# A change to a kernel

A Trainium2 kernel in raw Bass. Each change is traced through the code before it is run; then its result is given, and at the end why.

## The inputs

The reference program's inputs, by name, type and shape:

~~~text
L0_attn_x: float32 [4, 1024, 128]
L0_attn_W_qkv_v: float32 [32, 128]
L0_attn_W_qkv_u: float32 [384, 32]
L0_attn_W_o_v: float32 [32, 128]
L0_attn_W_o_u: float32 [128, 32]
L0_ffn_gate_w1: float32 [128, 128]
L0_ffn_gate_b1: float32 [128]
L0_ffn_gate_w2: float32 [8, 128]
L0_ffn_gate_b2: float32 [8]
L0_ffn_W1: float32 [512, 128]
L0_ffn_b1: float32 [512]
L0_ffn_W2: float32 [128, 512]
L0_ffn_b2: float32 [128]
L0_ffn_TW1: float32 [8, 512, 128]
L0_ffn_Tb1: float32 [8, 512]
L0_ffn_TW2: float32 [8, 128, 512]
L0_ffn_Tb2: float32 [8, 128]
L1_attn_Wq: float32 [128, 128]
L1_attn_Wk: float32 [128, 128]
L1_attn_Wv: float32 [128, 128]
L1_ffn_Wqkv: float32 [6, 128, 3072]
L1_ffn_q_scale: float32 [6, 64]
L1_ffn_k_scale: float32 [6, 64]
L1_ffn_Wo: float32 [6, 1024, 128]
L1_ffn_ln_g: float32 [6, 128]
L1_ffn_ln_b: float32 [6, 128]
L1_ffn_W1: float32 [6, 128, 682]
L1_ffn_b1: float32 [6, 682]
L1_ffn_W2: float32 [6, 341, 128]
L1_ffn_b2: float32 [6, 128]
~~~

## The kernel

This version passes the check below. Parts that the changes do not touch are left out, as marked.

~~~python
from contextlib import ExitStack
import concourse.bass as bass
import numpy as np
from concourse import mybir
F32 = mybir.dt.float32
BF16 = mybir.dt.bfloat16
ALU = mybir.AluOpType
ACT = mybir.ActivationFunctionType
AX_X = mybir.AxisListType.X
P = 128
BATCH, SEQ, DIM = 4, 1024, 128
TOKENS = BATCH * SEQ
# ... lines 13 to 16 left out
HEADS = 16
HD = DIM // HEADS
RANK = 32
FF, EXPERTS = 512, 8
DEPTH, DH, WIN = 6, 64, 32
INNER = HEADS * DH
# ... lines 23 to 32 left out
FIRST = 1
def ds(start, n):
    return bass.ds(start, n)
# ... lines 36 to 51 left out
    nc.tensor.matmul(stat[:, 1, :], ones[:, :], sq[:, :], start=True, stop=True).then_inc(ln["var"], 1)
# ... lines 53 to 65 left out
def build(nc, A, out_dram):
    with ExitStack() as whole:
        def keep(name, shape, dt=F32):
            return whole.enter_context(nc.sbuf_tensor(name, shape, dt))
        XT = keep("XT", [P, TOKENS])
        X0 = 0
        ident = keep("ident", [P, P])
        ones = keep("ones", [P, P])
        eps = keep("eps", [P, 1])
# ... lines 75 to 88 left out
        with ExitStack() as ctx:
            vals = ctx.enter_context(nc.sbuf_tensor("a1_vals", [P, TILES, HEADS, HD + 1], F32))
            attn = ctx.enter_context(nc.sbuf_tensor("a1_attn", [P, TILES, DIM], F32))
# ... lines 92 to 95 left out
        with ExitStack() as ctx:
            vals = ctx.enter_context(nc.sbuf_tensor("a2_vals", [P, TILES, HEADS, HD + 1], F32))
            attn = ctx.enter_context(nc.sbuf_tensor("a2_attn", [P, TILES, DIM], F32))
# ... lines 99 to 101 left out
        XS = keep("XS", [P, BATCH * (SEQ + 1)])
        windowed(nc, A, XT, ident, ones, eps, XS)
        last_norm(nc, XT, XS, ones, eps, out_dram)
def project(nc, A, tag, XT, X0, vals, q_parts, k_parts, low_rank):
    with ExitStack() as ctx:
        def sb(name, shape, dt=F32):
            return ctx.enter_context(nc.sbuf_tensor(f"{tag}p_{name}", shape, dt))
# ... lines 109 to 113 left out
        part = sb("part", [P, 2, 3, CH], BF16)
# ... lines 115 to 122 left out
        with nc.Block() as block:
            @block.sync
            def _(sp):
# ... lines 126 to 132 left out
                for c in range(CHUNKS):
                    b, col = c // 2, c % 2 * CH
# ... lines 135 to 191 left out
def attention(nc, A, tag, vals, attn, q_parts, k_parts, ident, causal):
    with ExitStack() as ctx:
        def sb(name, shape, dt=F32):
            return ctx.enter_context(nc.sbuf_tensor(f"{tag}_{name}", shape, dt))
# ... lines 196 to 229 left out
        v_ready, consts, cast, zeroed = sem("v_ready"), sem("consts", 0), sem("cast"), sem("zeroed")
# ... lines 231 to 438 left out
def finish(nc, A, tag, XT, X0, attn, ident, ones, eps, low_rank):
    with ExitStack() as ctx:
        def sb(name, shape, dt=F32):
            return ctx.enter_context(nc.sbuf_tensor(f"{tag}f_{name}", shape, dt))
# ... lines 443 to 503 left out
def expert_ffn(nc, A, XT, X0, ones, eps):
    WC = 2 * FF + FF // P + 1
    B1, B2 = 2 * FF, 2 * FF + FF // P
    with ExitStack() as ctx:
        def sb(name, shape, dt=F32):
            return ctx.enter_context(nc.sbuf_tensor(f"ffn_{name}", shape, dt))
# ... lines 510 to 518 left out
        hid = sb("hid", [P, CH])
# ... lines 520 to 522 left out
        gate = sb("gate", [P, EXPERTS])
# ... lines 524 to 535 left out
        with nc.Block() as block:
# ... lines 537 to 576 left out
            def _(act):
                act.wait_ge(weights, 96)
                with act.Fori(0, BATCH) as b:
# ... lines 580 to 585 left out
                    for half in range(2):
                        for f in range(4):
                            act.wait_ge(u_done, b * 8 + (half * 4 + f + 1) + FIRST)
                            act.wait_ge(y_done, b * 2 + half + FIRST)
                            nc.scalar.activation(u[:, f, :], p_u[:, f % 2, :], ACT.Gelu_apprx_tanh,
                                                 bias=merged[:, B1 + f:B1 + f + 1]).then_inc(u_kept, 1)
# ... lines 592 to 621 left out
def windowed(nc, A, XT, ident, ones, eps, XS):
    PAIR = 2 * P
    PPL = TOKENS // PAIR
    PPB = SEQ // PAIR
    PAIRS = DEPTH * PPL
# ... lines 627 to 629 left out
    with ExitStack() as ctx:
        def sb(name, shape, dt=F32):
            return ctx.enter_context(nc.sbuf_tensor(f"w_{name}", shape, dt))
        sem = semaphores(nc, ctx, "w")
        wk = sb("wk", [P, INNER])
        wq = sb("wq", [P, INNER])
        wv = sb("wv", [P, INNER])
        wo = sb("wo", [P, INNER // P, DIM])
# ... lines 638 to 643 stand in the diff
        tabk = sb("tabk", [P, 2, PAIR])
        notfirst = sb("notfirst", [P, PPB])
        center = sb("center", [P, P])
        headsum = sb("headsum", [P, 2, WIN])
        headcast = sb("headcast", [P, 8, P], BF16)
        maskb = sb("maskb", [P, PPB, CH], BF16)
        identb = sb("identb", [P, P], BF16)
        xg = sb("xg", [P, PAIR])
# ... lines 652 to 658 left out
        nrm = sb("nrm", [P, 4, HEADS])
# ... lines 660 to 666 left out
        rkb = sb("rkb", [P, PAIR], BF16)
# ... lines 668 to 672 left out
        probs = sb("probs", [P, 4, 2, QH, 2 * WIN])
        probsT = sb("probsT", [P, 4, 2, QH, 2, WIN])
# ... lines 675 to 681 stand in the diff
        rsh = sb("rsh", [P, PAIR])
        gl = sb("gl", [P, 3, PAIR])
        hid = sb("hid", [P, 3, PAIR])
        p_a = ctx.enter_context(nc.psum_tensor("w_pa", [P, 4, CH], F32))
        p_r = [ctx.enter_context(nc.psum_tensor(f"w_pr{j}", [P, 2, PAIR], F32)) for j in range(3)]
        p_c = ctx.enter_context(nc.psum_tensor("w_pc", [P, 2, PAIR], F32))
# ... lines 688 to 695 left out
        FFN = (("g", 0, 0, 0), ("g", 1, 0, 1), ("g", 2, 1, 0), ("a", 2, 1, 1), ("a", 0, 2, 0), ("a", 1, 2, 1))
        def s_of(g):
            return p_a[:, g, :].rearrange("p (t c j) -> p t c j", t=2, c=QH)
        def o_of(w):
# ... lines 700 to 709 stand in the diff
            *(f"{k}{j}" for k in ("rk", "kt") for j in range(4)),
            *(f"unit{u}" for u in range(8)), *(f"read{u}" for u in range(8)), *(f"sin{u}" for u in range(8)), *(f"sq{u}" for u in range(8)),
            *(f"add{u}" for u in range(8)), *(f"v{k}" for k in range(4)), *(f"vk{k}" for k in range(4)),
            *(f"{k}{g}" for k in ("mx", "nm", "ex", "den", "rden", "pn", "pt") for g in range(4)))})
        S["x2"] = sem("x2", FIRST + PPL)
        def col(m):
            return m % PPL * PAIR + m % PPL // PPB
        with nc.Block() as block:
            @block.sync
            def _(sp):
                sp.dma_start(rot[:, :, :], A["c_rot"]).then_inc(S["consts"], 16)
                sp.dma_start(ksum[:, :, :], A["c_wmask"]).then_inc(S["consts"], 16)
                sp.dma_start(qT[:, 0:4, :], A["c_headcast"]).then_inc(S["consts"], 16)
                sp.dma_start(headsum[:, :, :], A["c_headsum"]).then_inc(S["consts"], 16)
                for dst, name in ((notfirst, "c_notfirst"), (center, "c_center"), (scales, "w_scales")):
                    sp.dma_start(dst[:, :], A[name]).then_inc(S["consts"], 16)
                def load_k(l):
                    sp.dma_start(wk[:, :], A["w_k"][l]).then_inc(S["wk"], 16)
                def load_q(l):
                    sp.dma_start(wq[:, :], A["w_q"][l]).then_inc(S["wq"], 16)
                def load_v(l):
                    sp.dma_start(wv[:, :], A["w_v"][l]).then_inc(S["wv"], 16)
                def load_o(l):
                    sp.dma_start(wo[:, :, :], A["w_o"][l]).then_inc(S["wo"], 16)
                def load_1(l):
                    sp.dma_start(w1[:, :], A["w_1"][l]).then_inc(S["w1"], 16)
# ... lines 736 to 741 stand in the diff
                def shift_v(m):
                    sp.wait_ge(S["vk1"], m + 1 + FIRST)
                    sp.dma_start(Vp[WIN:P, 0, :], V[0:P - WIN, 0, :]).then_inc(S["vshift"], 16)
# ... lines 745 to 751 stand in the diff
                    carry_v(m0)
                    shift_v(m0)
# ... lines 754 to 769 stand in the diff
                        sp.wait_ge(S["unit7"], m0 + PPL + FIRST)
                        load_q(l + 1)
                    carry_v(m0 + PPL - 1)
                    shift_v(m0 + PPL - 1)
                    if l + 1 < DEPTH:
                        sp.wait_ge(S["v3"], m0 + PPL + FIRST)
                        load_v(l + 1)
            @block.gpsimd
            def _(pool):
# ... lines 779 to 785 stand in the diff
                    lo = m % PPB * PAIR
                    at = m // PPL * 4 + 2 * a
                    nc.gpsimd.tensor_tensor(
                        tab[:, :, :], rot[:, 2 * a:2 * a + 2, ds(lo, PAIR)],
                        scales[:, ds(at, 2)].unsqueeze(2).broadcast_to([P, 2, PAIR]), ALU.mult).then_inc(S[done], 1)
                def table_q(m):
                    pool.wait_ge(S["sin7"], m + FIRST)
                    pool.wait_ge(S["read7"], m + FIRST)
                    table(tabq, 0, m, "tabq")
                def table_k(m):
                    pool.wait_ge(S["sin3"], m + FIRST)
                    pool.wait_ge(S["read3"], m + FIRST)
                    table(tabk, 1, m, "tabk")
                def rotate(u, m):
# ... lines 800 to 809 left out
                    nc.gpsimd.tensor_tensor((ksum if u < 4 else qT)[:, b:b + 2, :], cosb[:, u % 4, :, :],
                                            sinb[:, u % 4, :, :], ALU.add).then_inc(S[f"add{u}"], 1)
                def copy_x(m):
                    pool.wait_ge(S["x2"], m + 1 + FIRST)
                    pool.wait_ge(S["v3"], m + FIRST)
                    nc.gpsimd.tensor_copy(xg[:, :], XS[:, ds(col(m), PAIR)]).then_inc(S["xg"], 1)
                def carry_k(m):
                    pool.wait_ge(S["scored"], m + FIRST)
                    nc.gpsimd.tensor_tensor(
                        kT[:, :, 0:WIN], kT[:, :, PAIR:PAIR + WIN],
                        notfirst[:, ds(m % PPB, 1)].unsqueeze(2).broadcast_to([P, 8, WIN]),
                        ALU.mult).then_inc(S["kcarry"], 1)
                def scale_probs(g, m):
                    pool.wait_ge(S[f"rden{g}"], m + 1 + FIRST)
# ... lines 824 to 830 stand in the diff
                            rotate(u, n)
                    if attend:
                        for g in ORDER:
                            scale_probs(g, n - 1)
                    if early:
                        table_q(n + 1)
                        copy_x(n + 1)
                        for u in range(4):
                            rotate(u, n + 1)
                        if more:
                            table_k(n + 2)
                table_k(0)
                table_q(0)
                pool.wait_ge(S["xs"], 4 + FIRST)
                copy_x(0)
# ... lines 846 to 858 stand in the diff
                    if u < 4:
                        w = wk
                        if u == 0:
                            pe.wait_ge(S["x2"], m + 1 + FIRST)
                            pe.wait_ge(S["wk"], m // PPL * 16 + 16)
                        pe.wait_ge(*((S[f"vk{u + 1}"], m + FIRST) if u < 3 else (S["sq0"], m + 1 + FIRST)))
                    else:
                        w = wq
                        if u == 4:
                            pe.wait_ge(S["wq"], m // PPL * 16 + 16)
# ... lines 869 to 874 left out
                def norms(m):
                    pe.wait_ge(S["sq7"], m + 1 + FIRST)
                    for a in (1, 0):
                        for j in range(2):
                            for c in range(QH):
                                u = 4 * (1 - a) + 2 * j + c // 2
                                mm = nc.tensor.matmul(N2_BANK[32 * c:32 * c + 32, a, :], headsum[:, j, :],
                                                      sq[:, u, c % 2, :], start=j == 0, stop=j == 1,
                                                      skip_group_check=True)
                    mm.then_inc(S["n2"], 1)
                def turn_norms(m):
                    pe.wait_ge(S["n2c"], m + 1 + FIRST)
                    pe.wait_ge(S["sq6"], m + 1 + FIRST)
                    for a in range(2):
                        for t in range(2):
# ... lines 890 to 898 stand in the diff
                        mm = nc.tensor.transpose(p_c[:, 0, t * P:(t + 1) * P],
                                                 three[:, t, :, :].rearrange("p a h -> p (a h)"), ident[:, :])
                    mm.then_inc(S["kturned"], 1)
                def spread_norms(m, after_ffn):
                    pe.wait_ge(S["rkb"], m + 1 + FIRST)
                    for k in range(4):
# ... lines 905 to 911 stand in the diff
                            mm = nc.tensor.matmul(RK_BANK[k][:, j, :], headcast[:, 2 * k + j, :],
                                                  rkb[:, :], start=True, stop=True)
                        mm.then_inc(S[f"rk{k}"], 1)
                def project_v(m):
                    pe.wait_ge(S["xg"], m + 1 + FIRST)
                    pe.wait_ge(S["wv"], m // PPL * 16 + 16)
                    for k in range(4):
# ... lines 919 to 923 left out
                        nc.tensor.matmul(V_BANK[k][:, :, :].rearrange("p a b -> p (a b)"), xg[:, t * P:(t + 1) * P],
# ... lines 925 to 946 left out
                def values(m):
# ... lines 948 to 964 left out
                                                skip_group_check=True)
                    mm.then_inc(S["valued"], 1)
# ... lines 967 to 973 stand in the diff
                        mm = nc.tensor.matmul(p_c[:, 0, :], wo[:, p, :], oT[:, p, :, :].rearrange("p t q -> p (t q)"),
                                              start=p == 0, stop=p == HEADS // 2 - 1)
# ... lines 976 to 993 stand in the diff
                                pe.wait_ge(S[("gl01", "hid2", "hid")[bank]], m + FIRST)
# ... lines 995 to 1041 stand in the diff
                pe.wait_ge(S["cleared"], 1 + FIRST)
                pe.wait_ge(S["cast"], 1 + FIRST)
                pe.wait_ge(S["cast2"], 1 + FIRST)
# ... lines 1045 to 1058 stand in the diff
                def square(u, m):
                    act.wait_ge(S[f"read{u}"], m + 1 + FIRST)
                    if u == 0:
                        act.wait_ge(S["n2"], m + FIRST)
                    nc.scalar.square(sq[:, u, :, :], UNIT_BANK[u][:, :, :]).then_inc(S[f"sq{u}"], 1)
                def exps(g, t, m):
# ... lines 1065 to 1067 left out
                    for c in range(QH):
                        op = nc.scalar.activation(probs[:, g, t, c, :], s_of(g)[:, t, c, :], ACT.Exp,
                                                  bias=nm[:, g, t, c:c + 1],
# ... lines 1071 to 1073 left out
                def keep_norms(m):
                    act.wait_ge(S["n2"], m + 1 + FIRST)
                    act.wait_ge(S["nturned"], m + FIRST)
                    nc.scalar.copy(n2[:, :, :], N2_BANK[:, :, :]).then_inc(S["n2c"], 1)
                def norm_root(m):
                    act.wait_ge(S["nrm"], m + 1 + FIRST)
                    act.wait_ge(S["rn"], m + FIRST)
                    nc.scalar.activation(rn0[:, :, :], nrm[:, :, :], ACT.Ln).then_inc(S["lnn"], 1)
                    act.wait_ge(S["lnn"], m + 1 + FIRST)
                    nc.scalar.activation(rn0[:, :, :], rn0[:, :, :], ACT.Exp, scale=-0.5).then_inc(S["rn0"], 1)
                def square_x(m):
                    act.wait_ge(S["xc"], m + 1 + FIRST)
                    nc.scalar.square(xsq[:, :], xc[:, :]).then_inc(S["xsq"], 1)
# ... lines 1087 to 1093 stand in the diff
                    nc.scalar.preload_act_table(ACT.Gelu)
                    act.wait_ge(S["vecs"], m // PPL * 16 + 16)
                    act.wait_ge(S["hid"], m + FIRST)
                    for k in range(3):
                        act.wait_ge(S["f1" if k == 2 else "f0"], m + 1 + FIRST)
                        n = KCH[k][1] - KCH[k][0]
                        op = nc.scalar.activation(gl[0:n, k, :], F_BANK[k // 2][0:n, k % 2, :], ACT.Gelu,
                                                  bias=vecs[0:n, 7 + k:8 + k])
                        if k:
                            op.then_inc(S[("gl01", "gl")[k - 1]], 1)
                def keep_out(m):
                    act.wait_ge(S["valued"], m + 1 + FIRST)
# ... lines 1106 to 1109 left out
                def keep_v(m):
                    for k in range(4):
                        act.wait_ge(S[f"v{k}"], m + 1 + FIRST)
                        if k == 0:
                            act.wait_ge(S["valued"], m + FIRST)
                        if k == 2:
# ... lines 1116 to 1122 stand in the diff
                    if late:
                        square(4, n)
                    if attend:
                        exps(2, 0, n - 1)
                    if late:
                        square(5, n)
                    if attend:
                        exps(2, 1, n - 1)
                    if late:
                        square(6, n)
# ... lines 1133 to 1153 stand in the diff
                        keep_v(n)
# ... lines 1155 to 1173 stand in the diff
                nc.vector.memset(XS[0:64, :].rearrange("p (b s) -> p b s", s=BCOLS)[:, :, SEQ:BCOLS], 0.0)
                for b in range(BATCH):
                    nc.vector.tensor_copy(XS[0:64, b * BCOLS:b * BCOLS + SEQ], XT[0:64, b * SEQ:(b + 1) * SEQ])
                    nc.vector.tensor_copy(XS[64:128, b * BCOLS + 1:(b + 1) * BCOLS],
                                          XT[64:128, b * SEQ:(b + 1) * SEQ]).then_inc(S["xs"], 1)
                nc.vector.tensor_copy(identb[:, :], ident[:, :]).then_inc(S["cast"], 1)
                dve.wait_ge(S["consts"], 7 * 16)
                nc.vector.tensor_copy(headcast[:, :, :].rearrange("p a f -> p (a f)"),
                                      qT[:, 0:4, :].rearrange("p a f -> p (a f)"))
                nc.vector.tensor_copy(maskb[:, :, :].rearrange("p a f -> p (a f)"),
                                      ksum[:, :, :].rearrange("p a f -> p (a f)")).then_inc(S["cast2"], 1)
                dve.wait_ge(S["cast2"], 1 + FIRST)
                dve.wait_ge(S["cleared"], 1 + FIRST)
# ... lines 1187 to 1196 left out
                def maximum(g, m):
# ... lines 1198 to 1204 left out
                    nc.vector.scalar_tensor_tensor(
                        nm[:, g, :, :].rearrange("p t c -> p (t c)"), mx[:, g, :], -1.0,
                        scale_of(g).rearrange("p t c -> p (t c)"), ALU.mult, ALU.mult).then_inc(S[f"nm{g}"], 1)
# ... lines 1208 to 1214 left out
                def turn_probs(g, m):
                    dve.wait_ge(S[f"pn{g}"], m + 1 + FIRST)
                    dve.wait_ge(S["valued"], m + FIRST)
# ... lines 1218 to 1242 stand in the diff
                                                   ALU.mult).then_inc(S["rsh"], 1)
                    dve.wait_ge(S["xr"], m + 1 + FIRST)
                    dve.wait_ge(S["rsh"], m + 1 + FIRST)
# ... lines 1246 to 1252 stand in the diff
                    dve.wait_ge(S["rn0"], m + FIRST)
                    src = T_BANK[:, :, :].rearrange("p a (t c r) -> p (a t) c r", t=2, c=QH)[:, :, :, 0:4]
                    nc.vector.tensor_scalar(nrm[:, :, :].rearrange("p a (c r) -> p a c r", c=QH), src, 1e-24, None,
                                            ALU.max).then_inc(S["nrm"], 1)
                def norm_newton(m):
                    dve.wait_ge(S["rn0"], m + 1 + FIRST)
                    nc.vector.tensor_tensor(rnh[:, :, :], nrm[:, :, :], rn0[:, :, :], ALU.mult).then_inc(S["rna"], 1)
                    dve.wait_ge(S["rna"], m + 1 + FIRST)
                    nc.vector.scalar_tensor_tensor(rnh[:, :, :], rnh[:, :, :], -0.5, rn0[:, :, :], ALU.mult,
                                                   ALU.mult).then_inc(S["rnh"], 1)
                    dve.wait_ge(S["rnh"], m + 1 + FIRST)
                    nc.vector.scalar_tensor_tensor(rn[:, :, :], rnh[:, :, :], 1.5, rn0[:, :, :], ALU.add,
                                                   ALU.mult).then_inc(S["rn"], 1)
# ... lines 1266 to 1281 left out
                    nc.vector.tensor_copy(rkb[:, :], p_c[:, 0, :]).then_inc(S["rkb"], 1)
                def scale_k(m):
                    for k in range(4):
# ... lines 1285 to 1289 left out
                        nc.vector.tensor_tensor(kT[:, b, WIN:WIN + PAIR], ksum[:, b, :], RK_BANK[k][:, :, :],
                                                ALU.mult).then_inc(S[f"kt{k}"], 1)
# ... lines 1292 to 1295 left out
                def gate(m):
                    dve.wait_ge(S["out"], m + FIRST)
                    for k in (2, 0, 1):
                        dve.wait_ge(S["f2" if k < 2 else "f1"], m + 1 + FIRST)
                        dve.wait_ge(S["gl"], m + 1 + FIRST)
                        n = KCH[k][1] - KCH[k][0]
                        bank, at = (1, 1) if k == 2 else (2, k)
                        op = nc.vector.scalar_tensor_tensor(hid[0:n, k, :], F_BANK[bank][0:n, at, :],
# ... lines 1304 to 1342 stand in the diff
                    if late:
                        keep_scale(n)
                    if attend:
                        turn_probs(1, n - 1)
# ... lines 1347 to 1371 stand in the diff
            return ctx.enter_context(nc.sbuf_tensor(f"last_{name}", shape, dt))
        sem = semaphores(nc, ctx, "last")
        resid, sq, sd = sb("resid", [P, CH]), sb("sq", [P, CH]), sb("sd", [P, CH])
        stat = ctx.enter_context(nc.psum_tensor("last_stat", [P, 2, CH], F32))
        ln = {k: sem(f"ln_{k}") for k in ("resid", "mean", "sq", "var", "sd", "inv", "cent", "out")}
# ... lines 1377 to 1403 left out
def shape_constants():
# ... lines 1405 to 1410 left out
    before = np.where(c[None, :] < r[:, None], f32(-1e30), f32(0))
# ... lines 1412 to 1418 left out
    notfirst = np.ones((P, pairs), f32)
    notfirst[:, 0] = 0
    center = (ident - f32(1.0 / DIM)).astype(f32)
# ... lines 1422 to 1446 left out
def layout(i):
# ... lines 1448 to 1458 left out
    w2 = np.zeros((DEPTH, 3 * P, DIM), np.float32)
# ... lines 1460 to 1491 left out
def kernel(**inputs):
# ... lines 1493 to 1497 left out
    A = {k[3:]: nc.dram_tensor(k, v.shape, mybir.dt.from_np(v.dtype), kind="ExternalInput").ap()
# ... lines 1499 to 1503 left out
~~~

## The check

Each version is built for the chip and then run in the instruction-level simulator with its race detector on. The run must end, and the outputs must be finite and agree with the reference within bounds. A version can fail by a data race, a semaphore race, a deadlock, NaN or inf, wrong values, a read of memory that it has not written, or a refusal by the build. The simulator fills memory that was never written with NaN and refuses most reads of bytes that still belong to an earlier tile. The race detector takes semaphore waits and drains, with what follows from them, as order. Queue order serves between TensorE's matmuls and transposes, except in the row-tile case below; on another engine it does not order a compute instruction's write after an earlier compute instruction's read, whatever the distance. It also counts as data races, when nothing orders them, two engines on one PSUM bank and 32-partition quadrant, reads included; two matmuls from different row tiles of one tiling mode into one bank and quadrant; and two Pool instructions in which different Q7 cores both read or both write the same 16 partitions, the cores being counted from each operand's start partition. A wait on an engine's compute instruction covers its earlier compute instructions. Most reads of SBUF or PSUM bytes last written under another tensor's name are refused, padding included.

## Change 1, to the kernel above

~~~diff
--- before.py
+++ after.py
@@ -638,6 +638,7 @@
         w1 = sb("w1", [P, 2 * DI])
         w2 = sb("w2", [P, 3, DIM])
         vecs = sb("vecs", [P, 10])
+        vecn = sb("vecn", [P, 2])
         scales = sb("scales", [P, DEPTH * 4])
         rot = sb("rot", [P, 4, SEQ])
         tabq = sb("tabq", [P, 2, PAIR])
@@ -675,7 +676,7 @@
         V = sb("V", [P, 2, INNER])
         Vp = sb("Vp", [P, 2, INNER])
         oT = sb("oT", [P, HEADS // 2, 2, P])
-        x1 = sb("x1", [P, PAIR + 1])
+        xo = sb("xo", [P, PAIR])
         xc = sb("xc", [P, PAIR])
         xsq = sb("xsq", [P, PAIR])
         rs0 = sb("rs0", [P, PAIR])
@@ -700,10 +701,10 @@
             return p_a[:, w, :].rearrange("p (b t q) -> p b t q", b=HEADS // 2, t=2)
         def scale_of(g):
             return rqs[:, :, :, g % 2 * 2 + g // 2]
-        LOADS = ("consts", "wk", "wq", "wv", "wo", "w1", "w2", "vecs", "vcarry", "vshift")
+        LOADS = ("consts", "wk", "wq", "wv", "wo", "w1", "w2", "vecs", "vecn", "vcarry", "vshift")
         S = {k: sem(k, 0) for k in LOADS}
         S.update({k: sem(k) for k in (
-            "cleared", "cast", "cast2", "xs", "tabq", "tabk", "xg", "kcarry", "scored", "valued", "y", "x1p", "x1",
+            "cleared", "cast", "cast2", "xs", "tabq", "tabk", "xg", "kcarry", "scored", "valued", "y", "x1",
             "cx", "xc", "xsq", "var", "lnv", "rs0", "rsv", "rsh", "xr", "xn1", "xn", "f0", "f1", "f2", "gl01",
             "gl", "hid2", "hid", "out", "rqs", "ok", "n2", "n2c", "nturned", "nrm", "lnn", "rn0", "rna", "rnh",
             "rn", "hi", "rest", "mid", "three", "kturned", "rkb",
@@ -736,6 +737,8 @@
                 def load_2(l):
                     sp.dma_start(w2[:, :, :], A["w_2"][l]).then_inc(S["w2"], 16)
                     sp.dma_start(vecs[:, :], A["w_vecs"][l]).then_inc(S["vecs"], 16)
+                def load_n(l):
+                    sp.dma_start(vecn[:, :], A["w_vecs"][l][:, 0:2]).then_inc(S["vecn"], 16)
                 def carry_v(m):
                     sp.wait_ge(S["valued"], m + FIRST)
                     sp.dma_start(Vp[0:WIN, 0, :], V[P - WIN:P, 1, :]).then_inc(S["vcarry"], 16)
@@ -745,7 +748,7 @@
                     sp.dma_start(Vp[0:WIN, 1, :], V[P - WIN:P, 0, :]).then_inc(S["vshift"], 16)
                     sp.wait_ge(S["vk3"], m + 1 + FIRST)
                     sp.dma_start(Vp[WIN:P, 1, :], V[0:P - WIN, 1, :]).then_inc(S["vshift"], 16)
-                load_k(0), load_q(0), load_v(0), load_o(0), load_1(0), load_2(0)
+                load_k(0), load_q(0), load_v(0), load_o(0), load_1(0), load_2(0), load_n(0)
                 sp.wait_ge(S["cleared"], 1 + FIRST)
                 for l in range(DEPTH):
                     m0 = l * PPL
@@ -754,16 +757,21 @@
                     if l:
                         sp.wait_ge(S["y"], m0 + FIRST)
                         load_o(l)
-                        sp.wait_ge(S["f2"], m0 + FIRST)
-                        load_1(l)
                     carry_v(m0 + 1)
                     shift_v(m0 + 1)
                     if l:
+                        sp.wait_ge(S["xn"], m0 + FIRST)
+                        load_n(l)
+                        sp.wait_ge(S["f2"], m0 + FIRST)
+                        load_1(l)
+                    carry_v(m0 + 2)
+                    shift_v(m0 + 2)
+                    if l:
                         sp.wait_ge(S["x2"], m0 + PPL + FIRST)
                         load_2(l)
-                    with sp.Fori(0, PPL - 3) as i:
-                        carry_v(i + (m0 + 2))
-                        shift_v(i + (m0 + 2))
+                    with sp.Fori(0, PPL - 4) as i:
+                        carry_v(i + (m0 + 3))
+                        shift_v(i + (m0 + 3))
                     if l + 1 < DEPTH:
                         sp.wait_ge(S["unit3"], m0 + PPL + FIRST)
                         load_k(l + 1)
@@ -779,7 +787,6 @@
                 for tile in (V, Vp):
                     nc.gpsimd.memset(tile[:, :, :], 0.0)
                 nc.gpsimd.memset(three[:, :, :, :], 0.0)
-                nc.gpsimd.memset(x1[:, :], 0.0)
                 nc.gpsimd.memset(kT[:, :, :], 0.0).then_inc(S["cleared"], 1)
                 pool.wait_ge(S["consts"], 7 * 16)
                 def table(tab, a, m, done):
@@ -824,7 +831,7 @@
                     p = probs[:, g, :, :, :].rearrange("p t c j -> p (t c) j")
                     nc.gpsimd.tensor_tensor(p, p, rden[:, g, :].unsqueeze(2).broadcast_to([P, 2 * QH, 2 * WIN]),
                                             ALU.mult).then_inc(S[f"pn{g}"], 1)
-                def turn(n, attend, finish, late, early, more=True):
+                def turn(n, attend, late, early, more=True):
                     if late:
                         carry_k(n)
                         for u in range(4, 8):
@@ -846,13 +853,14 @@
                 for u in range(4):
                     rotate(u, 0)
                 table_k(1)
-                turn(0, False, False, True, True)
-                turn(1, True, False, True, True)
-                with nc.Fori(0, PAIRS - 4, engines=bass.OrderedEngineSet([pool.engine]), hint_back_edge=True) as i:
-                    turn(i + 2, True, True, True, True)
-                turn(PAIRS - 2, True, True, True, True, more=False)
-                turn(PAIRS - 1, True, True, True, False)
-                turn(PAIRS, True, True, False, False)
+                turn(0, False, True, True)
+                turn(1, True, True, True)
+                turn(2, True, True, True)
+                with nc.Fori(0, PAIRS - 5, engines=bass.OrderedEngineSet([pool.engine]), hint_back_edge=True) as i:
+                    turn(i + 3, True, True, True)
+                turn(PAIRS - 2, True, True, True, more=False)
+                turn(PAIRS - 1, True, True, False)
+                turn(PAIRS, True, False, False)
             @block.tensor
             def _(pe):
                 def unit(u, m):
@@ -890,9 +898,9 @@
                             mm = nc.tensor.transpose(T_BANK[:, a, t * P:(t + 1) * P], n2[:, a, t * P:(t + 1) * P],
                                                      ident[:, :])
                     mm.then_inc(S["nturned"], 1)
-                def turn_back(m, after_ffn):
+                def turn_back(m, mixing):
                     pe.wait_ge(S["three"], m + 1 + FIRST)
-                    if after_ffn:
+                    if mixing:
                         pe.wait_ge(S["rsv"], m - 1 + FIRST)
                     pe.wait_ge(S["rkb"], m + FIRST)
                     for t in range(2):
@@ -905,7 +913,7 @@
                         if k == 3:
                             pe.wait_ge(S["kt0"], m + 1 + FIRST)
                         elif after_ffn:
-                            pe.wait_ge(S[("gl01", "hid2", "hid")[k]], m - 1 + FIRST)
+                            pe.wait_ge(S[("gl01", "hid2", "hid")[k]], m - 2 + FIRST)
                         else:
                             pe.wait_ge(S[("sq7", "n2c", "nrm")[k]], m + 1 + FIRST)
                         for j in range(2):
@@ -967,7 +975,8 @@
                 def mix(m, has_next):
                     pe.wait_ge(S["wo"], m // PPL * 16 + 16)
                     pe.wait_ge(S["ok"], m + 1 + FIRST)
-                    pe.wait_ge(S["x2"], m + PPL + FIRST)
+                    pe.wait_ge(S["x1"], m + FIRST)
+                    pe.wait_ge(S["x2"], m + (PPL - 1) + FIRST)
                     if has_next:
                         pe.wait_ge(S["rkb"], m + 2 + FIRST)
                     for p in range(HEADS // 2):
@@ -976,18 +985,19 @@
                     mm.then_inc(S["y"], 1)
                 def centre(m):
                     pe.wait_ge(S["x1"], m + 1 + FIRST)
-                    nc.tensor.matmul(p_c[:, 1, :], center[:, :], x1[:, 0:PAIR], start=True,
+                    nc.tensor.matmul(p_c[:, 1, :], center[:, :], XS[:, ds(col(m), PAIR)], start=True,
                                      stop=True).then_inc(S["cx"], 1)
                 def variance(m):
                     pe.wait_ge(S["xsq"], m + 1 + FIRST)
-                    nc.tensor.matmul(p_c[:, 0, :], ones[:, :], xsq[:, :], start=True, stop=True).then_inc(S["var"], 1)
-                def ffn_in(m, late, attend):
-                    pe.wait_ge(S["w1"], m // PPL * 16 + 16)
-                    pe.wait_ge(S["xn"], m + 1 + FIRST)
-                    for what, k, bank, at in FFN:
+                    nc.tensor.matmul(p_c[:, 1, :], ones[:, :], xsq[:, :], start=True, stop=True).then_inc(S["var"], 1)
+                def ffn_in(m, part, late, attend):
+                    if part == 0:
+                        pe.wait_ge(S["w1"], m // PPL * 16 + 16)
+                        pe.wait_ge(S["xn"], m + 1 + FIRST)
+                    for what, k, bank, at in FFN[3 * part:3 * part + 3]:
                         if at == 0:
                             if late:
-                                pe.wait_ge(S[("sq7", "n2c", "nrm")[bank]], m + 3 + FIRST)
+                                pe.wait_ge(S[("sq7", "n2c", "nrm")[bank]], m + 4 + FIRST)
                             elif attend:
                                 pe.wait_ge(S[("vk2", "vk3", "vk1")[bank]], PAIRS + FIRST)
                             else:
@@ -995,47 +1005,50 @@
                         lo, hi = KCH[k]
                         off = DI if what == "g" else 0
                         mm = nc.tensor.matmul(F_BANK[bank][0:hi - lo, at, :], w1[:, off + lo:off + hi],
-                                              xc[:, :], start=True, stop=True)
+                                              xo[:, :], start=True, stop=True)
                         if at == 1:
                             mm.then_inc(S[f"f{bank}"], 1)
-                def ffn_out(m, late):
+                def ffn_out(m, late, mixing):
                     pe.wait_ge(S["w2"], m // PPL * 16 + 16)
                     pe.wait_ge(S["hid"], m + 1 + FIRST)
                     if late:
-                        pe.wait_ge(S["rkb"], m + 3 + FIRST)
+                        pe.wait_ge(S["rkb"], m + 4 + FIRST)
+                    elif mixing:
+                        pe.wait_ge(S["rsv"], m + 2 + FIRST)
                     for k, (lo, hi) in enumerate(KCH):
                         mm = nc.tensor.matmul(p_c[:, 1, :], w2[0:hi - lo, k, :], hid[0:hi - lo, k, :],
                                               start=k == 0, stop=k == 2)
                     mm.then_inc(S["out"], 1)
-                def turn(n, attend, finish, late, early):
+                def turn(n, attend, mixing, feed, late, early):
                     if attend:
                         scores(n - 1)
                     if late:
                         for u in (4, 5, 6):
                             unit(u, n)
-                    if finish:
+                    if mixing:
                         mix(n - 2, attend)
                     if late:
                         unit(7, n)
-                    if finish:
+                        norms(n)
+                    if mixing:
                         centre(n - 2)
                     if late:
-                        norms(n)
-                    if finish:
+                        turn_norms(n)
+                    if feed:
+                        ffn_in(n - 3, 0, late, attend)
+                    if mixing:
                         variance(n - 2)
-                    if late:
-                        turn_norms(n)
-                    if finish:
-                        ffn_in(n - 2, late, attend)
-                    if late:
-                        turn_back(n, finish)
+                    if feed:
+                        ffn_in(n - 3, 1, late, attend)
+                    if late:
+                        turn_back(n, mixing)
                     if attend:
                         values(n - 1)
                     if late:
-                        spread_norms(n, finish)
+                        spread_norms(n, feed)
                         project_v(n)
-                    if finish:
-                        ffn_out(n - 2, late)
+                    if feed:
+                        ffn_out(n - 3, late, mixing)
                     if early:
                         for u in range(4):
                             unit(u, n + 1)
@@ -1045,14 +1058,16 @@
                 pe.wait_ge(S["xs"], 4 + FIRST)
                 for u in range(4):
                     unit(u, 0)
-                turn(0, False, False, True, True)
-                turn(1, True, False, True, True)
-                with nc.Fori(0, PAIRS - 4, engines=bass.OrderedEngineSet([pe.engine]), hint_back_edge=True) as i:
-                    turn(i + 2, True, True, True, True)
-                turn(PAIRS - 2, True, True, True, True)
-                turn(PAIRS - 1, True, True, True, False)
-                turn(PAIRS, True, True, False, False)
-                turn(PAIRS + 1, False, True, False, False)
+                turn(0, False, False, False, True, True)
+                turn(1, True, False, False, True, True)
+                turn(2, True, True, False, True, True)
+                with nc.Fori(0, PAIRS - 5, engines=bass.OrderedEngineSet([pe.engine]), hint_back_edge=True) as i:
+                    turn(i + 3, True, True, True, True, True)
+                turn(PAIRS - 2, True, True, True, True, True)
+                turn(PAIRS - 1, True, True, True, True, False)
+                turn(PAIRS, True, True, True, False, False)
+                turn(PAIRS + 1, False, True, True, False, False)
+                turn(PAIRS + 2, False, False, True, False, False)
             @block.scalar
             def _(act):
                 nc.scalar.preload_act_table_set("natural_log_exp_and_others")
@@ -1087,7 +1102,7 @@
                 def var_root(m):
                     act.wait_ge(S["var"], m + 1 + FIRST)
                     act.wait_ge(S["xn1"], m + FIRST)
-                    nc.scalar.activation(rs0[:, :], p_c[:, 0, :], ACT.Ln, bias=eps[:, 0:1]).then_inc(S["lnv"], 1)
+                    nc.scalar.activation(rs0[:, :], p_c[:, 1, :], ACT.Ln, bias=eps[:, 0:1]).then_inc(S["lnv"], 1)
                     act.wait_ge(S["lnv"], m + 1 + FIRST)
                     nc.scalar.activation(rs0[:, :], rs0[:, :], ACT.Exp, scale=-0.5).then_inc(S["rs0"], 1)
                 def gelu(m):
@@ -1116,7 +1131,7 @@
                             act.wait_ge(S["vcarry"], m * 16 + 16)
                         nc.scalar.copy(V[:, k // 2, k % 2 * CH:(k % 2 + 1) * CH],
                                        V_BANK[k][:, :, :].rearrange("p a b -> p (a b)")).then_inc(S[f"vk{k}"], 1)
-                def turn(n, attend, finish, late, early):
+                def turn(n, attend, mixing, feed, late, early):
                     if attend:
                         exps(0, 0, n - 1)
                         exps(0, 1, n - 1)
@@ -1133,21 +1148,21 @@
                         square(7, n)
                     if attend:
                         exps(1, 0, n - 1)
-                    if finish:
+                    if late:
+                        keep_norms(n)
+                    if mixing:
                         square_x(n - 2)
                     if late:
-                        keep_norms(n)
-                    if finish:
-                        var_root(n - 2)
+                        norm_root(n)
                     if attend:
                         exps(1, 1, n - 1)
-                    if late:
-                        norm_root(n)
+                    if mixing:
+                        var_root(n - 2)
                     if attend:
                         exps(3, 0, n - 1)
                         exps(3, 1, n - 1)
-                    if finish:
-                        gelu(n - 2)
+                    if feed:
+                        gelu(n - 3)
                     if attend:
                         keep_out(n - 1)
                     if late:
@@ -1155,19 +1170,21 @@
                     if early:
                         for u in range(4):
                             square(u, n + 1)
-                    if finish:
+                    if feed:
                         nc.scalar.preload_act_table_set("natural_log_exp_and_others")
                 act.wait_ge(S["cleared"], 1 + FIRST)
                 for u in range(4):
                     square(u, 0)
-                turn(0, False, False, True, True)
-                turn(1, True, False, True, True)
-                with nc.Fori(0, PAIRS - 4, engines=bass.OrderedEngineSet([act.engine]), hint_back_edge=True) as i:
-                    turn(i + 2, True, True, True, True)
-                turn(PAIRS - 2, True, True, True, True)
-                turn(PAIRS - 1, True, True, True, False)
-                turn(PAIRS, True, True, False, False)
-                turn(PAIRS + 1, False, True, False, False)
+                turn(0, False, False, False, True, True)
+                turn(1, True, False, False, True, True)
+                turn(2, True, True, False, True, True)
+                with nc.Fori(0, PAIRS - 5, engines=bass.OrderedEngineSet([act.engine]), hint_back_edge=True) as i:
+                    turn(i + 3, True, True, True, True, True)
+                turn(PAIRS - 2, True, True, True, True, True)
+                turn(PAIRS - 1, True, True, True, True, False)
+                turn(PAIRS, True, True, True, False, False)
+                turn(PAIRS + 1, False, True, True, False, False)
+                turn(PAIRS + 2, False, False, True, False, False)
             @block.vector
             def _(dve):
                 nc.vector.memset(XS[64:128, :].rearrange("p (b s) -> p b s", s=BCOLS)[:, :, 0:1], 0.0)
@@ -1218,25 +1235,20 @@
                     nc.vector.transpose(probsT[:, g, :, :, :, :].rearrange("p t c k q -> p (t c k q)"),
                                         probs[:, g, :, :, :].rearrange("p t c j -> p (t c j)")).then_inc(S[f"pt{g}"], 1)
                 def residual(m):
-                    dve.wait_ge(S["x2"], m + PPL + FIRST)
-                    nc.vector.tensor_tensor(x1[64:128, 0:1], x1[64:128, PAIR:PAIR + 1],
-                                            notfirst[64:128, ds(m % PPB, 1)], ALU.mult).then_inc(S["x1p"], 1)
-                    dve.wait_ge(S["x1p"], m + 1 + FIRST)
                     dve.wait_ge(S["y"], m + 1 + FIRST)
                     c = col(m)
-                    nc.vector.tensor_tensor(x1[0:64, 0:PAIR], XS[0:64, ds(c, PAIR)], p_c[0:64, 0, :], ALU.add)
-                    nc.vector.tensor_tensor(x1[64:128, 1:PAIR + 1], XS[64:128, ds(c + 1, PAIR)], p_c[64:128, 0, :],
-                                            ALU.add).then_inc(S["x1"], 1)
+                    nc.vector.tensor_tensor(XS[0:64, ds(c, PAIR)], XS[0:64, ds(c, PAIR)], p_c[0:64, 0, :], ALU.add)
+                    nc.vector.tensor_tensor(XS[64:128, ds(c + 1, PAIR)], XS[64:128, ds(c + 1, PAIR)],
+                                            p_c[64:128, 0, :], ALU.add).then_inc(S["x1"], 1)
                 def keep_centred(m):
                     dve.wait_ge(S["cx"], m + 1 + FIRST)
-                    dve.wait_ge(S["f2"], m + FIRST)
                     nc.vector.tensor_copy(xc[:, :], p_c[:, 1, :]).then_inc(S["xc"], 1)
-                def layer_norm(m):
-                    dve.wait_ge(S["vecs"], m // PPL * 16 + 16)
+                def var_term(m):
                     dve.wait_ge(S["xsq"], m + 1 + FIRST)
                     dve.wait_ge(S["rs0"], m + 1 + FIRST)
-                    nc.vector.scalar_tensor_tensor(rsh[:, :], p_c[:, 0, :], eps[:, 0:1], rs0[:, :], ALU.add,
+                    nc.vector.scalar_tensor_tensor(rsh[:, :], p_c[:, 1, :], eps[:, 0:1], rs0[:, :], ALU.add,
                                                    ALU.mult).then_inc(S["rsv"], 1)
+                def layer_norm(m):
                     nc.vector.tensor_tensor(xc[:, :], xc[:, :], rs0[:, :], ALU.mult).then_inc(S["xr"], 1)
                     dve.wait_ge(S["rsv"], m + 1 + FIRST)
                     nc.vector.scalar_tensor_tensor(rsh[:, :], rsh[:, :], -0.5, rs0[:, :], ALU.mult,
@@ -1246,7 +1258,9 @@
                     nc.vector.scalar_tensor_tensor(xc[:, :], rsh[:, :], 1.5, xc[:, :], ALU.add,
                                                    ALU.mult).then_inc(S["xn1"], 1)
                     dve.wait_ge(S["xn1"], m + 1 + FIRST)
-                    nc.vector.tensor_scalar(xc[:, :], xc[:, :], vecs[:, 0:1], vecs[:, 1:2], ALU.mult,
+                    dve.wait_ge(S["f2"], m + FIRST)
+                    dve.wait_ge(S["vecn"], m // PPL * 16 + 16)
+                    nc.vector.tensor_scalar(xo[:, :], xc[:, :], vecn[:, 0:1], vecn[:, 1:2], ALU.mult,
                                             ALU.add).then_inc(S["xn"], 1)
                 def norm_floor(m):
                     dve.wait_ge(S["nturned"], m + 1 + FIRST)
@@ -1304,39 +1318,43 @@
                                                             vecs[0:n, 4 + k:5 + k], gl[0:n, k, :], ALU.add, ALU.mult)
                         if k:
                             op.then_inc(S["hid2" if k == 2 else "hid"], 1)
-                def second_residual(m):
+                def second_residual(m, mixing):
                     dve.wait_ge(S["out"], m + 1 + FIRST)
+                    if mixing:
+                        dve.wait_ge(S["cx"], m + 2 + FIRST)
                     c = col(m)
                     nc.vector.scalar_tensor_tensor(XS[0:64, ds(c, PAIR)], p_c[0:64, 1, :], vecs[0:64, 2:3],
-                                                   x1[0:64, 0:PAIR], ALU.add, ALU.add)
+                                                   XS[0:64, ds(c, PAIR)], ALU.add, ALU.add)
                     nc.vector.scalar_tensor_tensor(XS[64:128, ds(c + 1, PAIR)], p_c[64:128, 1, :], vecs[64:128, 2:3],
-                                                   x1[64:128, 1:PAIR + 1], ALU.add, ALU.add).then_inc(S["x2"], 1)
-                def turn(n, attend, finish, late, early):
+                                                   XS[64:128, ds(c + 1, PAIR)], ALU.add,
+                                                   ALU.add).then_inc(S["x2"], 1)
+                def turn(n, attend, mixing, feed, late, early):
                     if attend:
                         for g in ORDER:
                             maximum(g, n - 1)
                     if late:
                         for u in (4, 5, 6):
                             products(u, n)
-                    if finish:
+                    if mixing:
                         residual(n - 2)
                     if late:
                         products(7, n)
-                    if finish:
-                        keep_centred(n - 2)
                     if attend:
                         denominator(0, n - 1)
                         denominator(2, n - 1)
+                    if mixing:
+                        keep_centred(n - 2)
                     if late:
                         norm_floor(n)
-                    if finish:
-                        layer_norm(n - 2)
                     if attend:
                         turn_probs(0, n - 1)
                         turn_probs(2, n - 1)
                     if late:
                         norm_newton(n)
                         split_norms(n)
+                    if mixing:
+                        var_term(n - 2)
+                        layer_norm(n - 2)
                     if attend:
                         denominator(1, n - 1)
                         denominator(3, n - 1)
@@ -1347,25 +1365,27 @@
                         turn_probs(3, n - 1)
                     if late:
                         keep_parts(n)
-                    if finish:
-                        gate(n - 2)
+                    if feed:
+                        gate(n - 3)
                     if late:
                         scale_k(n)
-                    if finish:
-                        second_residual(n - 2)
+                    if feed:
+                        second_residual(n - 3, mixing)
                     if early:
                         for u in range(4):
                             products(u, n + 1)
                 for u in range(4):
                     products(u, 0)
-                turn(0, False, False, True, True)
-                turn(1, True, False, True, True)
-                with nc.Fori(0, PAIRS - 4, engines=bass.OrderedEngineSet([dve.engine]), hint_back_edge=True) as i:
-                    turn(i + 2, True, True, True, True)
-                turn(PAIRS - 2, True, True, True, True)
-                turn(PAIRS - 1, True, True, True, False)
-                turn(PAIRS, True, True, False, False)
-                turn(PAIRS + 1, False, True, False, False)
+                turn(0, False, False, False, True, True)
+                turn(1, True, False, False, True, True)
+                turn(2, True, True, False, True, True)
+                with nc.Fori(0, PAIRS - 5, engines=bass.OrderedEngineSet([dve.engine]), hint_back_edge=True) as i:
+                    turn(i + 3, True, True, True, True, True)
+                turn(PAIRS - 2, True, True, True, True, True)
+                turn(PAIRS - 1, True, True, True, True, False)
+                turn(PAIRS, True, True, True, False, False)
+                turn(PAIRS + 1, False, True, True, False, False)
+                turn(PAIRS + 2, False, False, True, False, False)
 def last_norm(nc, XT, XS, ones, eps, out_dram):
     with ExitStack() as ctx:
         def sb(name, shape, dt=F32):
~~~

### Trace

1. Hunks in order, with PPL = 16, PPB = 4 and PAIRS = 96.
 - SBUF: `vecn` [P,2] is added and `x1` [P,257] becomes `xo` [P,256].
 - Semaphores: `vecn` (from 0) is added and `x1p` is dropped.
 - SP: `load_n` is new. `load_1` and `load_2` move later, and the Fori covers m0+3..m0+14.
 - Pool: the x1 memset is gone, and the `finish` flag goes.
 - PE: FFN moves to pair n-3, `centre` reads XS, `variance` writes `p_c[:, 1]`, `ffn_in` is split in two, and the waits of `mix`, `spread_norms` and `ffn_out` are shifted.
 - ACT: `var_root` reads `p_c[:, 1]`. Norm work is reordered, and `gelu` takes n-3.
 - DVE: both residuals work in place in XS, `var_term` is split off, `layer_norm` ends in `xo`, and `second_residual` takes n-3.
 - All engines: one more peeled turn, up to PAIRS+2 on PE, ACT and DVE.

2. Trip counts. Peeled 0, 1, 2, then the Fori of 91 trips gives 3..93, then 94, 95, 96, 97, 98. Mixing runs in turns 2..97 (m = 0..95) and feed in 3..98 (m = 0..95). Pool ends at 96 with early in 0..94. SP per layer runs m0, m0+1, m0+2, twelve trips m0+3..m0+14, then m0+15. Each pair appears once.

3. Space: 1028 bytes leave; 1024 + 8 arrive. The semaphore count is unchanged. `xo` is first written by `layer_norm(0)` under its own name, before `ffn_in(0)`, which waits `xn`. `vecn` is loaded by `load_n(0)` before anything reads it.

4. Does in-place x1 keep the token shift? Rows 64..127 of pair m are written at c+1..c+256, and `centre(m)` reads c..c+255. Column c must therefore hold x1 of pair m-1. `residual(m-1)` put it there. `second_residual(m-1)`, in the same turn as `centre(m)`, would replace it with x2. It waits `dve.wait_ge(S["cx"], m + 2 + FIRST)`, which for its argument m-1 is the count after `centre(m)`. In turn 98 mixing is false, and no centre(96) exists. Closed.

5. The first pair of a batch used to take `notfirst`. `col(4)` = 1024 + 1 = 1025, the zero column of batch 1, while pair 3 writes 769..1024. The memset of column 0 of each batch is never overwritten, so zero is read. The value matches the former masked column.

6. Does `residual(m)` destroy old XS that others need? Column c+256 is also the first column of pair m+1. `unit(u, m+1)` is issued on PE in turns m and m+1, before `mix(m)` in turn m+2. `copy_x(m+1)` on Pool is covered because `project_v(m+1)` waits `xg` before that mix. `residual(m)` waits `y`, so both reads are finished. Next-layer readers wait x2: `copy_x(m+16)` needs m+17+FIRST, exactly the value after `second_residual(m)`, from its start of FIRST+16.

7. Bank p_c is 2 × 256 × 4 = 2048 bytes, so both halves are one bank and every access must be ordered. In a middle turn n, `mix(n-2)` waits x1 for pair n-3. It also waits x2 ≥ n-2+15+FIRST (that is, `second_residual(n-4)` in turn n-1) and rkb of n-1. `centre` waits x1. `variance` waits xsq, which follows xc. `var_root` waits var. `var_term` waits rs0.
 `turn_back(n)` waits rsv ≥ n-1+FIRST, pair n-2. `ffn_out(n-3)` waits rkb ≥ n+1+FIRST, which is `keep_parts(n)`. `second_residual` waits out. No overlap remains.

8. p_c at the ends. Turn 2: `mix(0)` needs x2 ≥ 16 and has 17; it needs x1 ≥ 1 and has 1. Turn 3: `mix(1)` needs x2 ≥ 17, already present, so `var_term(0)` must be covered otherwise. rkb(2) comes later on DVE and is waited. Turn 96: `ffn_out(93)` waits rsv ≥ 95+FIRST, pair 94, the one mixed there. Turn 97: `mix(95)` lacks the rkb wait, but x2 of pair 93 from turn 96 covers all earlier DVE work. Turn 98: `ffn_out(95)` has only `hid`, whose DVE increment follows `second_residual(94)`. Closed.

9. FFN banks. `ffn_in(n-3, 0)` waits sq7 and n2c at n+1+FIRST, and part 1 waits nrm at the same value. These are pair n's counts. `spread_norms(n, feed)` waits gl01, hid2 and hid ≥ n-2+FIRST, matching `gelu(n-3)` and `gate(n-3)`. Part 1's second matmul in bank 1 follows part 0's with no reader between them, as `gelu` waits f1 for k = 2. Each group is one start/stop matmul, so cleared bits harm nothing. Turn 96 waits vk of PAIRS; turns 97 and 98 wait the preceding pair's readers.

10. `keep_centred` lost its f2 wait. Is its write of `xc` ordered after the previous last read, `tensor_scalar(xo, xc, ...)` of pair n-3? PE waits xn for n-3 only after `centre(n-2)`, so that path is not available. However `centre` waits x1 of n-2, which DVE increments after that read, and a wait covers earlier instructions of the engine. DVE then waits cx. Ordered. The square of the previous pair was covered by the `xsq` wait in `var_term`.

11. `xo`: its write waits `f2` ≥ m+FIRST, the end of `ffn_in(m-1)`, including all of its reads. Its read of `xc` waits xn1. `rs0` is rewritten only after xn1 of the previous pair, and `rsh` likewise, as DVE has waited xn1. `xsq` is rewritten after `var` of the previous pair was waited by `var_root`.

12. Cycle check in turn n. `layer_norm(n-2)` waits f2 of n-3. PE reaches it after `variance(n-2)` and nrm(n). `variance` needs `square_x`, which needs `keep_centred`; nrm comes from `norm_floor(n)`. Both lie ahead of `layer_norm` on DVE. `norm_floor` needs nturned, whose `turn_norms` follows `centre` and n2c; ACT issues `keep_norms` before `square_x`. `norm_root` precedes `var_root`, and `turn_norms` precedes `variance`. `turn_back` needs rsv, which DVE sends before `keep_parts`. No cycle among the printed waits.

13. SP at l = 1, m0 = 16. `load_n` waits xn ≥ 16+FIRST (`layer_norm(15)`, turn 17), in time for `layer_norm(16)` in turn 18. f2 of pair 15 arrives in turn 18 before `values(17)`, so `carry_v(18)` and `keep_v(18)` proceed. `load_2` waits x2 of pair 15 (turn 18); `gelu(16)` is in turn 19. DVE lost its own vecs wait, but `gate` waits `gl`, which ACT issues after waiting vecs. The old users of vecs, w1, w2 and vecn are all finished at the respective waits. Each count is 16(l+1).

14. Operand legality. `centre` takes XS at a register offset in SBUF, as the Pool and DVE lines already address it. In both residuals the output equals the SBUF input elementwise, with one PSUM input. Scalar and tensor both start at partition 0 or both at 64, so no quadrant mismatch arises. `vecn` is read per partition as fp32.

15. Weighing: no fault was found. The riskiest access is the in-place `second_residual` over the boundary column that `centre` of the next pair reads, closed by `dve.wait_ge(S["cx"], m + 2 + FIRST)`. Next is the rewrite of `xc`, closed through x1 and cx. The bodies of the left-out lines, which hold bank aliases, are the remaining doubt. The forecast is that the version passes.

Verdict before the run: it passes the check (chance of passing: 88 in 100).

### Result

The version passed the check. It also gave the right result on a Trainium2 chip.

## Why change 1 passed

A near version failed with a data race:

~~~text
PsumBankConflict: PSUM bank conflict (core 0): PE WRITE(w_pc) and the earlier Activation READ(w_pc) both use PSUM bank 7, partitions 0-31, and nothing orders them: the earlier instruction is Activation instruction #1221 and engine PE is only synchronized with Activation instructions through #1212.
Prior Instruction I-10748 : ACT Activation wait:S[w_xn1]>=1 out=[dt.float32@w_rs0_set:[[256, 128], [1, 256]]] in=[dt.float32@w_pc_set+256:[[512, 128], [1, 256]], dt.float32@eps_set:[[1, 128], [1, 1]], 1, 0] func=ActivationFunctionType.Ln  update:S[w_lnv]++1
[cut]
~~~

From that version to this one (the hunks that bear on the fault; 6 others are left out):

~~~diff
--- before.py
+++ after.py
@@ -902,5 +902,5 @@
                     pe.wait_ge(S["three"], m + 1 + FIRST)
                     if mixing:
-                        pe.wait_ge(S["x1"], m - 1 + FIRST)
+                        pe.wait_ge(S["rsv"], m - 1 + FIRST)
                     pe.wait_ge(S["rkb"], m + FIRST)
                     for t in range(2):
@@ -1238,9 +1244,10 @@
                     dve.wait_ge(S["cx"], m + 1 + FIRST)
                     nc.vector.tensor_copy(xc[:, :], p_c[:, 1, :]).then_inc(S["xc"], 1)
-                def layer_norm(m):
+                def var_term(m):
                     dve.wait_ge(S["xsq"], m + 1 + FIRST)
                     dve.wait_ge(S["rs0"], m + 1 + FIRST)
                     nc.vector.scalar_tensor_tensor(rsh[:, :], p_c[:, 1, :], eps[:, 0:1], rs0[:, :], ALU.add,
                                                    ALU.mult).then_inc(S["rsv"], 1)
+                def layer_norm(m):
                     nc.vector.tensor_tensor(xc[:, :], xc[:, :], rs0[:, :], ALU.mult).then_inc(S["xr"], 1)
                     dve.wait_ge(S["rsv"], m + 1 + FIRST)
@@ -1346,4 +1353,7 @@
                         norm_newton(n)
                         split_norms(n)
+                    if mixing:
+                        var_term(n - 2)
+                        layer_norm(n - 2)
                     if attend:
                         denominator(1, n - 1)
@@ -1356,6 +1366,4 @@
                     if late:
                         keep_parts(n)
-                    if mixing:
-                        layer_norm(n - 2)
                     if feed:
                         gate(n - 3)
~~~

The easiest place to break is the `p_c` bank. `variance` and `var_root` now use `p_c[:, 1, :]`, while `turn_back` transposes into `p_c[:, 0, ...]`. Both halves fill one 2 KiB bank, and the PSUM page and the check count bank and quadrant, not columns.

In the passing code `turn_back(n)` waits `pe.wait_ge(S["rsv"], m - 1 + FIRST)`, the `var_term` of pair n-2. That instruction follows `dve.wait_ge(S["rs0"], m + 1 + FIRST)`, and `rs0` is raised by the second activation of `var_root`, itself behind `lnv`. So the Ln read has ended before PE writes.

The near version waited `S["x1"]`, which says only that `residual(n-2)` was done. Its message names the Ln read at `w_pc_set+256` with `w_xn1>=1`, so pair 0, in turn 2. The PE instruction is not named; it is likely `turn_back(2)`, the only later `p_c` writer in that turn.

The wait alone would not do. There `layer_norm`, which held the `rsv` instruction, stood after `keep_parts`, which needs `turn_back`. With the new wait that would likely be a cycle (not run). Splitting off `var_term` and placing it before `keep_parts` avoids it.

The trace in hindsight. Step 7 decided it: it takes `p_c` as one bank and closes `turn_back(n)` with rsv for pair n-2, after `var_term` waits rs0. Step 12 adds that rsv comes before `keep_parts`, so no cycle. Recounted: `mix(n-2)` asks x2 for n+14, given by `second_residual(n-4)`; turn 97 asks 111, given by pair 93. Step 15 ranks the `cx` wait as riskiest, while the near run broke at the wait in `turn_back`, which step 7 had closed. Step 9 rests partly on left-out bank aliases, as step 15 admits; the pass settles that doubt for the simulator, and the chip run gave the right result.

To carry over. When a change moves an accumulator or statistic into the other half of a shared PSUM bank, check that each later TensorE write to either half waits on something after the last ScalarE or VectorE read, and that this signal is issued before anything needing that write.
